# A change to a kernel

A Trainium2 kernel in raw Bass. Each change is traced through the code before it is run; then its result is given, and at the end why.

## The inputs

From the reference program:

~~~python
kernel_name = 'mk_adaln_ffn_d1_seqx_r2_9d275b'
~~~

The reference program's inputs, by name, type and shape:

~~~text
x: float32 [16, 512, 512]
fside_16xSxS_0: float32 [16, 512, 512]
cond_64: float32 [16, 64]
mask_BxS_bk0: bool [16, 512]
L0_cond_g_in: float32 [512]
L0_cond_null_attn_bias: float32 [16]
L0_cond_Wq: float32 [512, 1024]
L0_cond_Wkv: float32 [512, 128]
L0_cond_Wo: float32 [1024, 512]
L0_cond_g_out: float32 [512]
L0_ffn_norm_weight: float32 [512]
L0_ffn_router_weight: float32 [16, 512]
L0_ffn_router_bias: float32 [16]
L0_ffn_fc1_weight: float32 [16, 2048, 512]
L0_ffn_fc1_bias: float32 [16, 2048]
L0_ffn_fc2_weight: float32 [16, 512, 2048]
L0_ffn_fc2_bias: float32 [16, 512]
~~~

## The kernel

This version passes the check below. Parts that the changes do not touch are left out, as marked.

~~~python
from contextlib import ExitStack
import concourse.bass as bass
import concourse.mybir as mybir
from concourse.alu_op_type import AluOpType as ALU
F32 = mybir.dt.float32
F32R = mybir.dt.float32r
BF16 = mybir.dt.bfloat16
# ... lines 8 to 13 stand in the diff
B, S, D = 16, 512, 512
H, DH = 16, 64
E, F = 16, 2048
N = B * S
NT = N // P
QT = S // P
KD = D // P
KO = H * DH // P
CAP = N // E
CT = CAP // P
# ... lines 24 to 29 left out
NONE = NT
KCOLS = 8
DEPTH = 7
# ... lines 33 to 35 left out
ATTEND_SIGNALS = {
# ... lines 37 to 41 left out
    "q_ready": 2, "q_kept": 2, "q_turned": 2, "qT_hi_done": 2, "qT_done": 2, "null_ready": 1, "null_summed": 1,
    "max_begun": 1, "hide_ready": 1, "bias_ready": 4, "scored": 4, "biased": 4, "tile_max": 4, "max_found": 1,
    "max_ready": 1, "max_kept": 1, "alpha_ready": 1, "probs_ready": 4, "pT_turned": 4, "pT_hi_done": 4,
    "pT_done": 4, "sum_kept": 1, "sum_ready": 1, "inv_ready": 1, "weight_ready": 1, "weight_turned": 1,
# ... lines 46 to 52 stand in the diff
        self.eng, self.sem, self.base, self.n = eng, sem, base, 0
    def inc(self, instruction):
        instruction.then_inc(self.sem, 1)
        self.n += 1
    def wait(self):
        self.eng.wait_ge(self.sem, self.base + self.n)
    def step(self, instruction):
        self.inc(instruction)
        self.wait()
def f32(ap):
    return ap.bitcast(F32)
def spread(ap, shape):
    return ap.unsqueeze(len(ap.shape)).to_broadcast(shape)
def alone(eng, passed):
    eng.sem_inc(passed, 1)
def make_lists(nc, ctx, io, keep):
    with ExitStack() as scope:
        def sb(name, shape, dt=F32):
            return scope.enter_context(nc.sbuf_tensor("lists_" + name, shape, dt))
        def sem(name):
            return ctx.enter_context(nc.semaphore("lists_" + name))
# ... lines 74 to 76 left out
        seen = sb("seen", [P, NT])
        seen_pair = sb("seen_pair", [P, NT, QT])
        tri = sb("tri", [P, QT, QT])
        zero = sb("zero", [P, NT * QT])
# ... lines 81 to 102 left out
        with nc.Block() as block:
            @block.sync
            def _(sp):
                sp.dma_start(mask8[:, :], io["mask"].to_broadcast([P, N])).then_inc(mask_in, 16)
# ... lines 107 to 109 left out
                sp.dma_start(keep["null_k"][:, :], io["null_k"].to_broadcast([P, DH])).then_inc(const_in, 16)
                for name in ("g_out", "norm_w"):
                    sp.dma_start(keep[name][:, :], io[name].to_broadcast([P, D])).then_inc(const_in, 16)
                sp.dma_start(keep["null_bias"][:, :], io["null_bias"].to_broadcast([P, H])).then_inc(const_in, 16)
                sp.dma_start(keep["router_b"][:, :], io["router_b"].to_broadcast([P, E])).then_inc(const_in, 16)
# ... lines 115 to 124 left out
            def _(pool):
# ... lines 126 to 140 left out
                pool.affine_select(out=ident[:, :], in_=ident[:, :], compare_op=ALU.not_equal, fill=1.0,
                                   base=0, pattern=[[-1, P]], channel_multiplier=1).then_inc(ident_done, 1)
# ... lines 143 to 147 left out
            def _(act):
                act.wait_ge(mask_in, 16)
                nc.scalar.activation(keep["hidden"][:, 0:NT, :], mask8[:, :].rearrange("p (t j) -> p t j", j=P),
                                     ACT.Copy, bias=MASKED, scale=-MASKED).then_inc(hidden_done, 1)
                act.wait_ge(gain_in, 16)
                for n, (raw, hi, _) in enumerate(splits):
                    act.wait_ge(raw_in[n], 16)
                    for k in range(KD):
                        last = nc.scalar.activation(hi[:, k, :], raw[:, k, :], ACT.Copy, scale=g_col[:, k:k + 1])
                    last.then_inc(hi_done, 1)
                act.wait_ge(hidden_done, 1)
            @block.vector
            def _(dve):
# ... lines 161 to 166 left out
                seen4 = seen[:, :].rearrange("p (b q) -> p b q", q=QT)
                has4 = has[:, :].rearrange("p (b q) -> p b q", q=QT)
                dve.wait_ge(mask_in, 16)
                words = mask8[:, :].bitcast(I32).rearrange("p (t j) -> p t j", j=P // 4)
                step.step(nc.vector.tensor_reduce(has[:, :], words, AX_X, ALU.max))
                step.step(nc.vector.tensor_scalar(has[:, :], has[:, :], 0.0, None, ALU.is_gt))
                step.step(nc.vector.tensor_copy(seen4[:, :, 0], has4[:, :, 0]))
                for q in range(1, QT):
                    step.step(nc.vector.tensor_tensor(seen4[:, :, q], seen4[:, :, q - 1], has4[:, :, q], ALU.max))
                pair5 = seen_pair[:, :, :].rearrange("p (b q) k -> p b q k", q=QT)
                for q in range(QT):
# ... lines 178 to 184 stand in the diff
                step.step(nc.vector.tensor_tensor(begin[:, :], ranks[:, :, QT - 1], begin[:, :], ALU.subtract))
                step.step(nc.vector.tensor_tensor(carry[:, :].rearrange("p (t k) -> p t k", k=QT), ranks,
                                                  spread(begin[:, :], [P, NT, QT]), ALU.subtract))
                step.inc(nc.vector.tensor_scalar(carry[:, :], carry[:, :], 1.0, None, ALU.is_gt))
                dve.wait_ge(iotas_done, 4)
                dve.wait_ge(slots_done, 1)
                step.inc(nc.vector.tensor_scalar(diag[:, :], off_diag[:, :], 0.0, None, ALU.is_equal))
                for a in range(2):
                    step.step(nc.vector.scalar_tensor_tensor(hit_k[:, a, :], rank_k[:, :], slot[:, a:a + 1], pairs,
                                                             ALU.is_equal, ALU.mult))
# ... lines 195 to 215 left out
                step.wait()
# ... lines 217 to 221 left out
def attend(nc, ctx, io, keep):
    with ExitStack() as scope:
        def sb(name, shape, dt=F32):
            return scope.enter_context(nc.sbuf_tensor("attend_" + name, shape, dt))
        signals = keep["signals"]
        counted = [s for group in signals.values() for s in group]
        def sem(name):
            return signals[name][0]
# ... lines 230 to 244 left out
        bias = sb("bias", [P, H, P])
# ... lines 246 to 251 left out
        sums, total, kept_sum = sb("sums", [P, H]), sb("total", [P, 2, H]), sb("kept_sum", [P, H])
# ... lines 253 to 266 left out
        bank = [scope.enter_context(nc.psum_tensor(f"attend_bank{n}", [P, 512], F32)) for n in range(8)]
# ... lines 268 to 299 left out
            sems(n, 2) for n in ("pv_ready", "pv_scaled", "old_scaled", "o_ready", "oT_hi_done", "oT_done"))
        proj_ready, y_ready, y_squared, y_rooted, y_root = (
            sem(n) for n in ("proj_ready", "y_ready", "y_squared", "y_rooted", "y_root"))
# ... lines 303 to 308 stand in the diff
        wo_raw = spread_w[:, :, :, :].rearrange("p w g q -> p (w g q)").rearrange("p (k d) -> p k d", d=D)
        def half_wo(a):
            return slice(a * KO // 2, (a + 1) * KO // 2)
# ... lines 312 to 315 left out
        def turns(eng, body):
# ... lines 317 to 319 left out
            with eng.Fori(0, full) as i:
# ... lines 321 to 323 left out
        def done(eng, signal, n):
            eng.wait_ge(signal, n + 2)
        def free(eng, signal, n):
            eng.wait_ge(signal, n + 1)
        with nc.Block() as block:
            @block.sync
            def _(sp):
# ... lines 331 to 350 left out
                def load_wo(a):
                    if a == 1:
                        sp.wait_ge(wo_done, 2)
                    sp.dma_start(wo_raw, io["wo"][:, half_wo(a), :]).then_inc(wo_in, 16)
                def weights_in(n):
                    if isinstance(n, int) and n == 0:
                        sp.wait_ge(wo_done, 3)
# ... lines 358 to 372 left out
                def fill(j):
                    tiles = slice(j * NT // DEPTH, (j + 1) * NT // DEPTH)
# ... lines 375 to 412 left out
                def shift(n, out, mean, r, ready, signal):
                    done(pool, ready, n)
                    alone(pool, passed)
                    nc.gpsimd.tensor_scalar(out, mean, r, -1.0, ALU.mult, ALU.mult).then_inc(signal, 1)
# ... lines 417 to 636 left out
            def _(dve):
# ... lines 638 to 671 left out
                def begin_max(n):
# ... lines 673 to 677 left out
                    nc.vector.scalar_tensor_tensor(neg_max[:, 0, :], null_dot[:, :], -SCALE, keep["null_bias"][:, :],
                                                   ALU.mult, ALU.add).then_inc(max_begun, 1)
                def add_bias(n, c):
# ... lines 681 to 684 left out
                    nc.vector.scalar_tensor_tensor(flat(sc[:, g, :]), b_s[c][:, :], SCALE, flat(bias[:, g, :]),
                                                   ALU.mult, ALU.add).then_inc(biased[c], 1)
                def highest(n, c):
                    g = slice(c * GH, (c + 1) * GH)
                    done(dve, biased[c], n)
                    free(dve, max_found, n)
                    nc.vector.tensor_reduce(neg_tile[:, g], sc[:, g, :], AX_X, ALU.max, negate=True)\
                        .then_inc(tile_max[c], 1)
                def raise_max(n):
# ... lines 694 to 703 left out
                    nc.vector.tensor_tensor(drop[:, :], neg_new[:, :], old, ALU.subtract).then_inc(max_ready, 1)
# ... lines 705 to 709 left out
                def new_sums(n):
# ... lines 711 to 720 left out
                    nc.vector.tensor_tensor(total[:, 1, :], kept_sum[:, :], sums[:, :], ALU.add).then_inc(sum_ready, 1)
# ... lines 722 to 726 left out
                    nc.vector.tensor_tensor(new[:, 0, :, :], kept_sum[:, :].rearrange("p (g t) -> p g t", t=2),
                                            new[:, 1, :, :], ALU.mult).then_inc(weight_ready, 1)
                def scale_new(n, b):
# ... lines 730 to 732 left out
                    nc.vector.tensor_tensor(flat(spread_w[:, 1, g, :]), b_pv[b][:, :], flat(spread_w[:, 1, g, :]),
                                            ALU.mult).then_inc(pv_scaled[b], 1)
# ... lines 735 to 737 left out
                def out_rows(n):
# ... lines 739 to 741 left out
                    nc.vector.scalar_tensor_tensor(xn[:, :], y[:, :], y_r[:, :], keep["norm_w"][:, :],
                                                   ALU.mult, ALU.mult).then_inc(xn_ready, 1)
                def keep_logits(n):
# ... lines 745 to 747 left out
                    nc.vector.tensor_tensor(flat(keep["logits"][:, bass.ds(at, 1), :]), b_lg[:, 0:E],
                                            keep["router_b"][:, :], ALU.add).then_inc(logits_kept, 1)
                nc.vector.memset(state[:, 1, :, :], 0.0).then_inc(begun, 1)
                nc.vector.memset(total[:, 0, :], 1.0).then_inc(begun, 1)
                nc.vector.memset(total[:, 1, :], 1.0).then_inc(begun, 1)
# ... lines 753 to 758 left out
                nc.vector.tensor_copy(flat(state[:, 0, :, :]), null_col[:, :].to_broadcast([P, KO * P])).then_inc(begun, 1)
                dve.wait_ge(begun, 1 + CONSTANTS)
                def split_wo(a):
# ... lines 762 to 767 stand in the diff
                    if on(-2):
                        begin_max(j - 2)
                    if on(0):
# ... lines 771 to 821 left out
                    if on(-1):
                        query_parts(j - 1, 0)
                    if on(-5):
# ... lines 825 to 830 stand in the diff
                def turned(n, out, source, parts, ready, signal):
                    done(pe, ready, n)
                    for k in range(parts):
                        last = nc.tensor.transpose(out[:, k * P:(k + 1) * P], source(k), ident[:, :])
                    last.then_inc(signal, 1)
                def key_rows(n):
                    turned(n, b_kx, lambda k: k_n[:, k * P:(k + 1) * P], KD, k_normed, kx_turned)
                def query_rows(n):
                    turned(n, b_qx, lambda k: q_n[:, k * P:(k + 1) * P], KD, q_normed, qx_turned)
                def keys_values(n):
                    done(pe, kx_done, n)
                    for k in range(KD):
                        last = matmul3(nc, b_kv[:, 0:3 * DH], (kx_hi[:, k, :], kx_lo[:, k, :]),
                                       (keep["wkv_hi"][:, k, :], keep["wkv_lo"][:, k, :]), k == 0, k == KD - 1)
                    last.then_inc(kv_ready, 1)
                def keys_turned(n):
                    turned(n, b_kT, lambda k: kkv[:, 0:P], 1, kv_kept, k_turned)
                def queries(n, a):
                    done(pe, qx_done, n)
                    cols = slice(a * 512, (a + 1) * 512)
                    for k in range(KD):
                        last = matmul3(nc, b_q[a][:, :], (qx_hi[:, k, :], qx_lo[:, k, :]),
                                       (keep["wq_hi"][:, k, cols], keep["wq_lo"][:, k, cols]), k == 0, k == KD - 1)
                    last.then_inc(q_ready[a], 1)
# ... lines 855 to 857 left out
                def scores(n, c):
                    done(pe, kT_done, n)
                    done(pe, qT_done[c // 2], n)
                    for m in range(GH // 2):
                        g = c * GH // 2 + m
                        last = matmul3(nc, b_s[c][:, 2 * m * P:2 * (m + 1) * P], (qT_hi[:, g, :], qT_lo[:, g, :]),
                                       (flat(kT_hi[:, :, :]), flat(kT_lo[:, :, :])), True, True)
                    last.then_inc(scored[c], 1)
                def probs_turned(n, c):
                    turned(n, b_pT[c], lambda k: sc[:, c * GH + k, :], GH, probs_ready[c], pT_turned[c])
                def products(n, b):
# ... lines 869 to 871 left out
                    for t in range(2):
                        place = slice(DH - t * DH, 3 * DH - t * DH)
                        heads = slice(8 * b + t, 8 * b + 8, 2)
                        last = matmul3(nc, b_pv[b][:, :], (v_hi[:, place], v_lo[:, place]),
                                       (pT_hi[:, heads, :], pT_lo[:, heads, :]), t == 0, t == 1)
                    last.then_inc(pv_ready[b], 1)
# ... lines 878 to 881 left out
                def project(n):
                    if isinstance(n, int) and n == 0:
                        pe.wait_ge(wo_done, 3)
                    done(pe, oT_done[0], n)
                    done(pe, oT_done[1], n)
                    for k in range(KO):
                        last = matmul3(nc, b_o[:, :], (oT_hi[:, k, :], oT_lo[:, k, :]),
                                       (keep["wo_hi"][:, k, :], keep["wo_lo"][:, k, :]), k == 0, k == KO - 1)
                    last.then_inc(proj_ready, 1)
                def rows_turned(n):
                    turned(n, b_xnT, lambda k: xn[:, k * P:(k + 1) * P], KD, xn_ready, xn_turned)
                def logits(n):
                    done(pe, xnT_copied, n)
                    for k in range(KD):
                        last = nc.tensor.matmul(b_lg[:, 0:E], xnT[:, k, :], keep["router_wT"][:, k, :],
                                                start=(k == 0), stop=(k == KD - 1))
                    last.then_inc(logit_ready, 1)
                pe.wait_ge(begun, 1 + CONSTANTS)
                def turn(j, on, upto, edge):
# ... lines 901 to 996 left out
                    if on(-2):
                        if edge:
                            pe.wait_ge(pT_done[2], upto(-3))
                        pe.wait_ge(logits_kept, upto(-7))
# ... lines 1001 to 1033 left out
        with nc.Block() as block:
# ... lines 1035 to 1039 left out
            def _(pool):
                for s in counted[1::4]:
                    pool.sem_clear(s)
            @block.scalar
            def _(act):
                for s in counted[2::4]:
                    act.sem_clear(s)
            @block.vector
            def _(dve):
                for s in counted[3::4]:
                    dve.sem_clear(s)
def route(nc, ctx, io, keep):
# ... lines 1052 to 1086 stand in the diff
        tile_id = sb("tile_id_r", [P, NT])
        part_id = sb("part_id_r", [P, 1])
        source = sb("source", [P, NT])
# ... lines 1090 to 1112 stand in the diff
                pool.iota(same_i[:, :], [[1, P]], base=P, channel_multiplier=-1).then_inc(same_int, 1)
                pool.iota(tile_id[:, :], [[1, NT]], base=0, channel_multiplier=0,
                          allow_small_or_imprecise_dtypes=True).then_inc(iota_ready, 1)
                pool.iota(part_id[:, :], [[1, 1]], base=0, channel_multiplier=1,
                          allow_small_or_imprecise_dtypes=True).then_inc(iota_ready, 1)
                pool.iota(keep["ids_a"][:, :], [[1, 16]], base=0, channel_multiplier=0,
                          allow_small_or_imprecise_dtypes=True).then_inc(iota_ready, 1)
                pool.iota(keep["ids_b"][:, :], [[1, 32]], base=0, channel_multiplier=0,
                          allow_small_or_imprecise_dtypes=True).then_inc(iota_ready, 1)
# ... lines 1122 to 1250 stand in the diff
                step.inc(nc.vector.tensor_copy(keep["pos_a"][:, :, :], pos_p[:, :, :]))
                step.step(nc.vector.tensor_scalar(pos_i[:, :, :], pos_i[:, :, :], 31, None, ALU.bitwise_and))
                step.inc(nc.vector.tensor_copy(keep["pos_b"][:, :, :], pos_i[:, :, :]))
                step.inc(nc.vector.tensor_copy(keep["tile_ids"][:, :], tile_id[:, :]))
                step.inc(nc.vector.tensor_copy(keep["part_id"][:, :], part_id[:, :]))
                step.wait()
            @block.sync
            def _(sp):
# ... lines 1259 to 1261 left out
                sp.dma_start(keep["meta_dram"].rearrange("(t p) c -> p t c", p=P), meta[:, :, :]).then_inc(meta_out, 16)
                sp.wait_ge(meta_out, 16)
def experts(nc, ctx, io, keep):
    HALF = CAP // 2
# ... lines 1266 to 1270 left out
    with ExitStack() as scope:
        def sb(name, shape, dt=F32):
            return scope.enter_context(nc.sbuf_tensor("experts_" + name, shape, dt))
        def sem(name):
            return ctx.enter_context(nc.semaphore("experts_" + name))
        def bank(name):
            return scope.enter_context(nc.psum_tensor("experts_" + name, [P, 512], F32))
# ... lines 1278 to 1308 left out
        rows = sb("rows", [P, CT, D])
# ... lines 1310 to 1325 left out
        meta_in, rows_in, rows_id_ready, next_ready = sem("meta_in"), sem("rows_in"), sem("rows_id_ready"), sem("next_ready")
# ... lines 1327 to 1332 left out
        with nc.Block() as block:
# ... lines 1334 to 1700 left out
            def _(pe):
# ... lines 1702 to 1715 left out
                def product(target, slot, w, side, x, first, last_in):
                    for k in range(2):
# ... lines 1718 to 1721 left out
                        for i, (left, right) in enumerate(((left_hi, right_hi), (left_hi, right_lo), (left_lo, right_hi))):
                            last = nc.tensor.matmul(target[:, 0:HALF], left, right, start=first and k == 0 and i == 0,
                                                    stop=last_in and k == 1 and i == 2, skip_group_check=True)
                    last.then_inc(product_done, 1)
                def fc2(e, q, f, c):
# ... lines 1727 to 1729 left out
                    cols = slice(c * P, (c + 1) * P)
                    last = matmul3(nc, b_y[c][:, :], (h_hi[:, slot, f, cols], h_lo[:, slot, f, cols]),
# ... lines 1732 to 1799 left out
                with pe.Fori(0, E - 1) as e:
                    side = pe.snap(e % 2)
                    for q in range(1, Q):
                        after_c0, after_p4, turned = None, None, None
                        if q in (4, 5):
                            after_c0 = lambda: turn_next(e + 1, (q - 4) * 2, e * Q + q)
                            if q == 5:
                                turned = lambda: pe.wait_ge(t_ready, (e + 1) * 8 + 1)
                            after_p4 = lambda: turn_next(e + 1, (q - 4) * 2 + 1, e * Q + q)
                        elif q == 6:
                            after_c0 = lambda: list_after(e + 2)
                            turned = lambda: pe.wait_ge(t_ready, (e + 1) * 8 + 5)
# ... lines 1812 to 1820 left out
def program(nc, io):
    ctx = ExitStack()
    with ctx:
        def sb(name, shape, dt=F32):
            return ctx.enter_context(nc.sbuf_tensor(name, shape, dt))
# ... lines 1826 to 1832 stand in the diff
            "meta_dram": nc.dram_tensor("meta_dram", [N, META], F32).ap(),
            "weight_dram": nc.dram_tensor("weight_dram", [4 * KO, P], F32).ap(),
            "kl_dram": nc.dram_tensor("kl_dram", [NPAIR, KCOLS], I32).ap(),
        }
        with ExitStack() as scope:
            def sa(name, shape, dt=F32):
                return scope.enter_context(nc.sbuf_tensor(name, shape, dt))
# ... lines 1840 to 1852 left out
            keep["signals"] = {name: [scope.enter_context(nc.semaphore(f"attend_{name}{k}")) for k in range(n)]
# ... lines 1854 to 1904 left out
~~~

## The check

Each version is built for the chip and then run in the instruction-level simulator with its race detector on. The run must end, and the outputs must be finite and agree with the reference within bounds. A version can fail by a data race, a semaphore race, a deadlock, NaN or inf, wrong values, a read of memory that it has not written, or a refusal by the build. The simulator fills memory that was never written with NaN and refuses most reads of bytes that still belong to an earlier tile. The race detector takes semaphore waits and drains, with what follows from them, as order. Queue order serves between TensorE's matmuls and transposes, except in the row-tile case below; on another engine it does not order a compute instruction's write after an earlier compute instruction's read, whatever the distance. It also counts as data races, when nothing orders them, two engines on one PSUM bank and 32-partition quadrant, reads included; two matmuls from different row tiles of one tiling mode into one bank and quadrant; and two Pool instructions in which different Q7 cores both read or both write the same 16 partitions, the cores being counted from each operand's start partition. A wait on an engine's compute instruction covers its earlier compute instructions. Most reads of SBUF or PSUM bytes last written under another tensor's name are refused, padding included.

## Change 1, to the kernel above

~~~diff
--- before.py
+++ after.py
@@ -8,6 +8,8 @@
 I32 = mybir.dt.int32
 U32 = mybir.dt.uint32
 U8 = mybir.dt.uint8
+I16 = mybir.dt.int16
+U16 = mybir.dt.uint16
 ACT = mybir.ActivationFunctionType
 AX_X = mybir.AxisListType.X
 P = 128
@@ -46,7 +48,7 @@
     "weight_copied": 1, "pv_ready": 2, "pv_scaled": 2, "old_scaled": 2, "o_ready": 2, "oT_hi_done": 2,
     "oT_done": 2, "proj_ready": 1, "y_ready": 1, "y_squared": 1, "y_rooted": 1, "y_root": 1, "xn_ready": 1,
     "xn_turned": 1, "xnT_copied": 1, "logit_ready": 1, "logits_kept": 1, "null_in": 1, "begun": 1, "passed": 1,
-    "wo_in": 1, "wo_hi_done": 1, "wo_done": 1,
+    "wo_in": 1, "wo_hi_done": 1, "wo_done": 1, "elsewhere": 1,
 }
 class Count:
     def __init__(self, eng, sem, base=0):
@@ -178,7 +180,7 @@
                     step.step(nc.vector.tensor_tensor(pair5[:, :, q, :], has4,
                                                       tri[:, q, :].unsqueeze(1).to_broadcast([P, B, QT]), ALU.mult))
                 pairs = seen_pair[:, :, :].rearrange("p t k -> p (t k)")
-                step.inc(nc.vector.tensor_copy(keep["seen"][:, :], seen[:, :]))
+                step.inc(nc.vector.tensor_scalar(keep["unseen"][:, :], seen[:, :], -1.0, 1.0, ALU.mult, ALU.add))
                 step.step(nc.vector.tensor_tensor_scan(rank_k[:, :], pairs, zero[:, :], 0.0, ALU.add, ALU.add))
                 ranks = rank_k[:, :].rearrange("p (t k) -> p t k", k=QT)
                 step.step(nc.vector.tensor_reduce(begin[:, :], seen_pair[:, :, :], AX_X, ALU.add))
@@ -303,6 +305,7 @@
         xn_ready, xn_turned, xnT_copied, logit_ready, logits_kept = (
             sem(n) for n in ("xn_ready", "xn_turned", "xnT_copied", "logit_ready", "logits_kept"))
         wo_in, wo_hi_done, wo_done = sem("wo_in"), sem("wo_hi_done"), sem("wo_done")
+        elsewhere = sem("elsewhere")
         null_in, begun, passed = sem("null_in"), sem("begun"), sem("passed")
         CONSTANTS = 9
         ident, half = keep["ident"], keep["half"]
@@ -762,6 +765,15 @@
                     dve.wait_ge(wo_hi_done, a + 2)
                     nc.vector.tensor_tensor(keep["wo_lo"][:, half_wo(a), :], wo_raw, f32(keep["wo_hi"][:, half_wo(a), :]),
                                             ALU.subtract).then_inc(wo_done, 1)
+                def logits_elsewhere(n):
+                    done(dve, logits_kept, n)
+                    spare = bias[:, 0:NT * E // P, :].rearrange("p h j -> p (h j)").rearrange("p (t e) -> p t e", e=E)
+                    nc.vector.tensor_tensor(spare, keep["logits"][:, NONE, :].unsqueeze(1).to_broadcast([P, NT, E]),
+                                            spread(keep["unseen"][:, :], [P, NT, E]), ALU.mult).then_inc(elsewhere, 1)
+                    dve.wait_ge(elsewhere, 1)
+                    nc.vector.tensor_tensor(keep["logits"][:, 0:NT, :], keep["logits"][:, 0:NT, :], spare, ALU.add)\
+                        .then_inc(elsewhere, 1)
+                    dve.wait_ge(elsewhere, 2)
                 def turn(j, on, upto, edge):
                     if edge and on(0) and 0 < j < 3:
                         split_wo(j - 1)
@@ -825,6 +837,8 @@
                         out_stats(j - 5)
                     if on(-7):
                         keep_logits(j - 7)
+                    if edge and not on(-3) and on(-4):
+                        logits_elsewhere(j - 7)
                 turns(dve, turn)
             @block.tensor
             def _(pe):
@@ -1052,35 +1066,55 @@
     J = NT // (P // E)
     L = P // E
     W = J * P
+    HW = W // 2
+    ROUNDS = 16
+    HALVES = ROUNDS // 2
+    CUT = 384
+    UNIT = 2.0 ** -16
     with ExitStack() as scope:
+        scope.enter_context(nc.allow_low_precision(reason="counts are whole numbers up to 1024"))
         def sb(name, shape, dt=F32):
             return scope.enter_context(nc.sbuf_tensor("route_" + name, shape, dt))
         def sem(name):
             return ctx.enter_context(nc.semaphore("route_" + name))
         def bank(name):
             return scope.enter_context(nc.psum_tensor("route_" + name, [P, 512], F32))
-        lg = sb("lg", [P, J, L, E])
-        gate = sb("gate", [P, J, L, E])
-        stand_in = sb("stand_in", [P, J, L, E])
-        unseen = sb("unseen", [P, NT])
+        gate = sb("gate", [P, NT, E])
         row_max = sb("row_max", [P, NT])
         row_sum = sb("row_sum", [P, NT])
+        none_sum = sb("none_sum", [P, NT])
+        lg = sb("lg", [P, J, L, E])
         val = sb("val", [P, W])
-        flag = sb("flag", [P, W])
+        mirror = sb("mirror", [P, W], I32)
+        key = sb("key", [P, W], I32)
+        low = sb("low", [P, W])
+        rest = sb("rest", [P, W])
+        reached_d = sb("reached_d", [P, W + CUT], BF16)
+        reached_a = sb("reached_a", [P, W + W - CUT], BF16)
+        count_d = sb("count_d", [P, 4], F32R)
+        count_a = sb("count_a", [P, 4], F32R)
+        none4 = sb("none4", [P, 4])
+        ladder = sb("ladder", [P, 4])
+        bound = sb("bound", [P, 4])
+        limit = [sb("limit_hi", [P, 4]), sb("limit_lo", [P, 4])]
+        next_limit = sb("next_limit", [P, 4])
+        met = sb("met", [P, 4])
+        steps = sb("steps", [P, 1])
+        base = sb("base", [P, 1])
+        found = [sb("found_hi", [P, 1]), sb("found_lo", [P, 1])]
         greater = sb("greater", [P, W])
         equal = sb("equal", [P, W])
-        rank = sb("rank", [P, W])
+        rank_g = sb("rank_g", [P, W])
+        rank_e = sb("rank_e", [P, W])
+        place_e = sb("place_e", [P, W])
+        flag = sb("flag", [P, W])
         zero = sb("zero", [P, W])
-        count = sb("count", [P, 1])
-        cand = sb("cand", [P, 1], I32)
-        undo = sb("undo", [P, 1], I32)
-        bit_f = sb("bit_f", [P, 1])
-        bit_i = sb("bit_i", [P, 1], I32)
-        need = sb("need", [P, 1])
+        share = sb("share", [P, 1])
         same_i = sb("same_i", [P, P], I32)
         same = sb("same", [P, P])
+        same_r = sb("same_r", [P, P], F32R)
+        same_h = sb("same_h", [P, P], F32R)
         before = sb("before", [P, P])
-        taken = sb("taken", [P, J, L, E])
         pos_f = sb("pos_f", [P, EP, NT])
         pos_i = sb("pos_i", [P, EP, NT], I32)
         pos_p = sb("pos_p", [P, EP, NT], I32)
@@ -1090,23 +1124,29 @@
         meta = sb("meta", [P, NT, META])
         b_val = [bank("b_val0"), bank("b_val1")]
         b_pos = [bank("b_pos0"), bank("b_pos1")]
-        b_cnt, b_gt, b_eq, b_sel = bank("b_cnt"), bank("b_gt"), bank("b_eq"), bank("b_sel")
-        lg_ready, val_turned, val_ready = sem("lg_ready"), sem("val_turned"), sem("val_ready")
+        b_met, b_gt, b_eq = bank("b_met"), bank("b_gt"), bank("b_eq")
+        lg_ready = sem("lg_ready")
+        val_turned, val_ready, key_ready, low_ready = sem("val_turned"), sem("val_ready"), sem("key_ready"), sem("low_ready")
         iota_ready, same_int, same_ready, before_ready = (
             sem("iota_ready"), sem("same_int"), sem("same_ready"), sem("before_ready"))
-        counted, summed, exp_ready, shifted = sem("counted"), sem("summed"), sem("exp_ready"), sem("shifted")
-        gt_counted, eq_counted, sel_counted = sem("gt_counted"), sem("eq_counted"), sem("sel_counted")
-        gt_summed, eq_summed, sel_summed = sem("gt_summed"), sem("eq_summed"), sem("sel_summed")
+        counted_d, counted_a, summed = sem("counted_d"), sem("counted_a"), sem("summed")
+        limit_ready, next_ready, met_ready, rest_ready = (
+            sem("limit_ready"), sem("next_ready"), sem("met_ready"), sem("rest_ready"))
+        shifted, exp_ready = sem("shifted"), sem("exp_ready")
+        gt_ranked, eq_ranked, gt_summed, eq_summed = (
+            sem("gt_ranked"), sem("eq_ranked"), sem("gt_summed"), sem("eq_summed"))
         pos_ready, pos_turned, meta_ready, meta_out = (
             sem("pos_ready"), sem("pos_turned"), sem("meta_ready"), sem("meta_out"))
-        r_step, r_bit = sem("r_step"), sem("r_bit")
-        BITS, UNROLL = 31, 10
-        def by_tile(ap):
-            return ap.rearrange("p (l j) e -> p j l e", j=J)
-        def by_tile1(ap):
-            return ap.rearrange("p (l j) -> p j l", j=J)
-        def over_experts(ap):
-            return by_tile1(ap).unsqueeze(3).to_broadcast([P, J, L, E])
+        r_step, r_soft = sem("r_step"), sem("r_soft")
+        by_row = keep["logits"][:, 0:NT, :].rearrange("p (l j) e -> p j l e", j=J)
+        high = key[:, :].bitcast(I16).rearrange("p (w two) -> p w two", two=2)[:, :, 1]
+        low_bits = key[:, :].bitcast(U16).rearrange("p (w two) -> p w two", two=2)[:, :, 0]
+        def searched(r):
+            return high if r < HALVES else rest[:, :]
+        def step_of(r):
+            return 4.0 ** (HALVES - 1 - r) if r < HALVES else UNIT * 4.0 ** (ROUNDS - 1 - r)
+        def limits(r):
+            return limit[0] if r < HALVES else limit[1]
         with nc.Block() as block:
             @block.gpsimd
             def _(pool):
@@ -1122,129 +1162,192 @@
                 pool.memset(zero[:, :], 0.0).then_inc(iota_ready, 1)
                 pool.memset(meta[:, :, :], 0.0).then_inc(iota_ready, 1)
                 pool.memset(pos_f[:, E:EP, :], -1.0).then_inc(iota_ready, 1)
+                pool.memset(share[:, :], -(CAP + 1.0) / L).then_inc(iota_ready, 1)
                 pool.wait_ge(same_ready, 1)
                 pool.affine_select(out=before[:, :], in_=same[:, :], compare_op=ALU.is_gt, fill=0.0, base=0,
                                    pattern=[[1, P]], channel_multiplier=-1).then_inc(before_ready, 1)
             @block.tensor
             def _(pe):
-                pe.wait_ge(lg_ready, 1)
                 for j in range(J):
+                    if j % 4 == 0:
+                        pe.wait_ge(lg_ready, j // 4 + 1)
                     last = nc.tensor.transpose(b_val[j // 4][:, (j % 4) * P:(j % 4 + 1) * P],
                                                lg[:, j, :, :].rearrange("p l e -> p (l e)"), keep["ident"][:, :])
-                last.then_inc(val_turned, 1)
-                pe.wait_ge(same_ready, 1)
-                with pe.Fori(0, BITS + 1) as i:
-                    pe.wait_ge(counted, i + 1)
-                    nc.tensor.matmul(b_cnt[:, 0:1], same[:, :], count[:, :], start=True, stop=True).then_inc(summed, 1)
-                pe.wait_ge(gt_counted, 1)
-                nc.tensor.matmul(b_gt[:, 0:1], same[:, :], count[:, :], start=True, stop=True).then_inc(gt_summed, 1)
+                    if j % 4 == 3:
+                        last.then_inc(val_turned, 1)
+                pe.wait_ge(same_ready, 3)
+                for r in range(ROUNDS):
+                    pe.wait_ge(counted_a, 2 * (r + 1))
+                    nc.tensor.matmul(b_met[:, 0:4], same_h[:, :], count_a[:, :], start=True, stop=False)
+                    pe.wait_ge(counted_d, 2 * (r + 1))
+                    nc.tensor.matmul(b_met[:, 0:4], same_r[:, :], count_d[:, :], start=False, stop=True).then_inc(summed, 1)
                 pe.wait_ge(before_ready, 1)
-                pe.wait_ge(eq_counted, 1)
-                nc.tensor.matmul(b_eq[:, 0:1], before[:, :], rank[:, W - 1:W], start=True, stop=True).then_inc(eq_summed, 1)
-                pe.wait_ge(sel_counted, 1)
-                nc.tensor.matmul(b_sel[:, 0:1], before[:, :], rank[:, W - 1:W], start=True, stop=True).then_inc(sel_summed, 1)
-                pe.wait_ge(pos_ready, 1)
+                pe.wait_ge(iota_ready, 8)
+                nc.tensor.matmul(b_gt[:, 0:1], same[:, :], share[:, :], start=True, stop=False)
+                nc.tensor.matmul(b_eq[:, 0:1], same[:, :], share[:, :], start=True, stop=False)
+                pe.wait_ge(gt_ranked, 1)
+                nc.tensor.matmul(b_gt[:, 0:1], before[:, :], rank_g[:, W - 1:W], start=False, stop=True).then_inc(gt_summed, 1)
+                nc.tensor.matmul(b_eq[:, 0:1], same[:, :], rank_g[:, W - 1:W], start=False, stop=False)
+                pe.wait_ge(eq_ranked, 1)
+                nc.tensor.matmul(b_eq[:, 0:1], before[:, :], rank_e[:, W - 1:W], start=False, stop=True).then_inc(eq_summed, 1)
                 for j in range(J):
+                    if j % 4 == 0:
+                        pe.wait_ge(pos_ready, j // 4 + 1)
                     last = nc.tensor.transpose(b_pos[j // 4][:, (j % 4) * P:(j % 4 + 1) * P],
                                                flag[:, j * P:(j + 1) * P], keep["ident"][:, :])
-                last.then_inc(pos_turned, 1)
+                    if j % 4 == 3:
+                        last.then_inc(pos_turned, 1)
             @block.scalar
             def _(act):
-                act.wait_ge(val_turned, 1)
                 for a in range(2):
-                    last = nc.scalar.activation(val[:, a * 512:(a + 1) * 512], b_val[a][:, :], ACT.Copy)
-                last.then_inc(val_ready, 1)
-                act.wait_ge(shifted, 1)
-                nc.scalar.activation(gate[:, :, :, :], gate[:, :, :, :], ACT.Exp).then_inc(exp_ready, 1)
+                    act.wait_ge(val_turned, a + 1)
+                    nc.scalar.activation(val[:, a * HW:(a + 1) * HW], b_val[a][:, :], ACT.Copy).then_inc(val_ready, 1)
+                act.wait_ge(key_ready, 2)
+                for r in range(ROUNDS):
+                    act.wait_ge(limit_ready, r + 1)
+                    for k, cols, out in ((1, slice(0, W), slice(0, W)), (3, slice(CUT, W), slice(W, 2 * W - CUT))):
+                        nc.scalar.activation(reached_a[:, out], searched(r)[:, cols], ACT.Sign, bias=limits(r)[:, k:k + 1],
+                                             scale=-1.0, accum_out=count_a[:, k:k + 1]).then_inc(counted_a, 1)
+                    if r == 1:
+                        nc.scalar.activation(low[:, :], low_bits, ACT.Copy, scale=UNIT).then_inc(low_ready, 1)
+                    elif r == 6:
+                        act.wait_ge(shifted, 4)
+                        nc.scalar.activation(gate[:, :, :], gate[:, :, :], ACT.Exp).then_inc(exp_ready, 1)
             @block.vector
             def _(dve):
                 step = Count(dve, r_step)
-                logits = by_tile(keep["logits"][:, 0:NT, :])
-                none = keep["logits"][:, NONE, :].unsqueeze(1).unsqueeze(1).to_broadcast([P, J, L, E])
-                step.step(nc.vector.tensor_scalar(unseen[:, :], keep["seen"][:, :], -1.0, 1.0, ALU.mult, ALU.add))
-                step.inc(nc.vector.tensor_tensor(lg[:, :, :, :], logits, over_experts(keep["seen"][:, :]), ALU.mult))
-                step.step(nc.vector.tensor_tensor(stand_in[:, :, :, :], none, over_experts(unseen[:, :]), ALU.mult))
-                nc.vector.tensor_tensor(lg[:, :, :, :], lg[:, :, :, :], stand_in[:, :, :, :], ALU.add).then_inc(lg_ready, 1)
+                soft = Count(dve, r_soft)
+                def tiles(a, n):
+                    return slice(a * NT // n, (a + 1) * NT // n)
+                rows = lg[:, :, :, :].rearrange("p j l e -> p (j l) e")
+                def highest(a):
+                    soft.inc(nc.vector.tensor_reduce(row_max[:, tiles(a, 2)], rows[:, tiles(a, 2), :], AX_X, ALU.max))
+                def shift(a):
+                    soft.wait()
+                    t = tiles(a, 4)
+                    nc.vector.tensor_tensor(gate[:, t, :], rows[:, t, :], spread(row_max[:, t], [P, NT // 4, E]),
+                                            ALU.subtract).then_inc(shifted, 1)
+                def total(a):
+                    dve.wait_ge(exp_ready, 1)
+                    t = tiles(a, 2)
+                    soft.inc(nc.vector.tensor_reduce(row_sum[:, t], gate[:, t, :], AX_X, ALU.add))
+                def invert():
+                    soft.wait()
+                    soft.inc(nc.vector.reciprocal(row_sum[:, :], row_sum[:, :]))
+                def normalise(a):
+                    soft.wait()
+                    t = tiles(a, 4)
+                    soft.inc(nc.vector.tensor_tensor(gate[:, t, :], gate[:, t, :], spread(row_sum[:, t], [P, NT // 4, E]),
+                                                     ALU.mult))
+                def rows_of_tiles():
+                    dve.wait_ge(iota_ready, 8)
+                    soft.inc(nc.vector.tensor_scalar(source[:, :], tile_id[:, :], -1.0, float(NONE), ALU.mult, ALU.add))
+                    soft.wait()
+                    soft.inc(nc.vector.tensor_tensor(source[:, :], source[:, :], keep["unseen"][:, :], ALU.mult))
+                beside = {0: (highest, 0), 1: (highest, 1), 2: (shift, 0), 3: (shift, 1), 4: (shift, 2), 5: (shift, 3),
+                          8: (total, 0), 9: (total, 1), 10: (invert,), 11: (normalise, 0), 12: (normalise, 1),
+                          13: (normalise, 2), 14: (normalise, 3), 15: (rows_of_tiles,)}
+                def search(r):
+                    last_hi, last_lo = r == HALVES - 1, r == ROUNDS - 1
+                    now, data = limits(r), searched(r)
+                    dve.wait_ge(limit_ready, r + 1)
+                    for k, cols, out in ((2, slice(0, W), slice(0, W)), (3, slice(0, CUT), slice(W, W + CUT))):
+                        nc.vector.tensor_scalar(reached_d[:, out], data[:, cols], now[:, k:k + 1], None, ALU.is_ge, ALU.add,
+                                                accum_out=count_d[:, k:k + 1]).then_inc(counted_d, 1)
+                    if last_hi or last_lo:
+                        nc.vector.tensor_scalar(base[:, :], now[:, 0:1], step_of(r) / 2, None, ALU.add).then_inc(next_ready, 1)
+                    else:
+                        nc.vector.tensor_scalar(next_limit[:, :], ladder[:, :], step_of(r + 1), now[:, 0:1],
+                                                ALU.mult, ALU.add).then_inc(next_ready, 1)
+                    if r in beside:
+                        task, *which = beside[r]
+                        task(*which)
+                    dve.wait_ge(summed, r + 1)
+                    nc.vector.scalar_tensor_tensor(met[:, :], b_met[:, 0:4], 0.0, bound[:, :], ALU.add, ALU.is_ge,
+                                                   accum_out=steps[:, :]).then_inc(met_ready, 1)
+                    dve.wait_ge(next_ready, r + 1)
+                    dve.wait_ge(met_ready, r + 1)
+                    if last_hi or last_lo:
+                        step.step(nc.vector.scalar_tensor_tensor(found[r // HALVES][:, :], steps[:, :], step_of(r), base[:, :],
+                                                                 ALU.mult, ALU.add))
+                    else:
+                        nc.vector.scalar_tensor_tensor(now[:, :], steps[:, :].to_broadcast([P, 4]), step_of(r),
+                                                       next_limit[:, :], ALU.mult, ALU.add).then_inc(limit_ready, 1)
+                for a in range(2):
+                    js = slice(a * J // 2, (a + 1) * J // 2)
+                    nc.vector.tensor_copy(lg[:, js, :, :], by_row[:, js, :, :]).then_inc(lg_ready, 1)
                 dve.wait_ge(same_int, 1)
                 step.step(nc.vector.tensor_scalar(same_i[:, :], same_i[:, :], E - 1, None, ALU.bitwise_and))
                 nc.vector.tensor_scalar(same[:, :], same_i[:, :], 0.0, None, ALU.is_equal).then_inc(same_ready, 1)
-                dve.wait_ge(lg_ready, 1)
-                rows = lg[:, :, :, :].rearrange("p j l e -> p (j l) e")
-                gates = gate[:, :, :, :].rearrange("p j l e -> p (j l) e")
-                step.step(nc.vector.tensor_reduce(row_max[:, :], rows, AX_X, ALU.max))
-                nc.vector.tensor_tensor(gates, rows, spread(row_max[:, :], [P, NT, E]), ALU.subtract).then_inc(shifted, 1)
-                def reach(limit):
-                    nc.vector.tensor_scalar(flag[:, :], val[:, :], limit, None, ALU.is_ge, ALU.add,
-                                            accum_out=count[:, :]).then_inc(counted, 1)
-                dve.wait_ge(val_ready, 1)
-                reach(0.0)
-                step.inc(nc.vector.memset(bit_f[:, :], float(1 << BITS)))
-                step.inc(nc.vector.memset(bit_i[:, :], 1 << (BITS - 1)))
-                dve.wait_ge(summed, 1)
-                step.step(nc.vector.tensor_scalar(undo[:, :], b_cnt[:, 0:1], float(CAP), -1.0, ALU.is_lt, ALU.mult))
-                nc.vector.tensor_scalar(cand[:, :], undo[:, :], 1 << (BITS - 1), None, ALU.bitwise_xor)\
-                    .then_inc(r_bit, 1)
-                def next_bit(i):
-                    dve.wait_ge(r_bit, 1 + i * 4)
-                    reach(cand[:, :].bitcast(F32))
-                    nc.vector.tensor_scalar(bit_f[:, :], bit_f[:, :], 0.5, None, ALU.mult).then_inc(r_bit, 1)
-                    nc.vector.tensor_scalar(bit_i[:, :], bit_i[:, :], 1, None, ALU.logical_shift_right).then_inc(r_bit, 1)
-                    dve.wait_ge(summed, i + 2)
-                    dve.wait_ge(r_bit, 1 + i * 4 + 2)
-                    nc.vector.tensor_scalar(undo[:, :], b_cnt[:, 0:1], float(CAP), bit_f[:, :], ALU.is_lt, ALU.mult)\
-                        .then_inc(r_bit, 1)
-                    dve.wait_ge(r_bit, 1 + i * 4 + 3)
-                    nc.vector.scalar_tensor_tensor(cand[:, :], undo[:, :], bit_i[:, :], cand[:, :],
-                                                   ALU.bitwise_xor, ALU.bitwise_xor).then_inc(r_bit, 1)
-                with dve.Fori(0, BITS // UNROLL) as i:
-                    for n in range(UNROLL):
-                        next_bit(i * UNROLL + n)
-                for n in range(BITS // UNROLL * UNROLL, BITS):
-                    next_bit(n)
-                dve.wait_ge(r_bit, 1 + BITS * 4)
-                limit = cand[:, :].bitcast(F32)
-                nc.vector.tensor_scalar(greater[:, :], val[:, :], limit, None, ALU.is_gt, ALU.add,
-                                        accum_out=count[:, :]).then_inc(gt_counted, 1)
-                step.step(nc.vector.tensor_scalar(equal[:, :], val[:, :], limit, None, ALU.is_equal))
-                dve.wait_ge(iota_ready, 7)
-                nc.vector.tensor_tensor_scan(rank[:, :], equal[:, :], zero[:, :], 0.0, ALU.add, ALU.add)\
-                    .then_inc(eq_counted, 1)
+                step.inc(nc.vector.memset(none4[:, :], 0.0))
+                for k in range(4):
+                    step.inc(nc.vector.memset(ladder[:, k:k + 1], float(k)))
+                step.inc(nc.vector.memset(bound[:, 0:1], 3.0e38))
+                step.inc(nc.vector.memset(bound[:, 1:2], CAP - L * W / 2.0))
+                step.inc(nc.vector.memset(bound[:, 2:3], float(CAP)))
+                step.inc(nc.vector.memset(bound[:, 3:4], CAP - L * (W - CUT) / 2.0))
+                dve.wait_ge(same_ready, 1)
+                nc.vector.tensor_copy(same_r[:, :], same[:, :]).then_inc(same_ready, 1)
+                nc.vector.tensor_scalar(same_h[:, :], same[:, :], -0.5, None, ALU.mult).then_inc(same_ready, 1)
+                step.wait()
+                step.inc(nc.vector.tensor_copy(count_d[:, :], none4[:, :]))
+                step.inc(nc.vector.tensor_copy(count_a[:, :], none4[:, :]))
+                step.inc(nc.vector.tensor_scalar(limit[1][:, :], ladder[:, :], step_of(HALVES), -UNIT / 2,
+                                                 ALU.mult, ALU.add))
+                step.wait()
+                nc.vector.tensor_scalar(limit[0][:, :], ladder[:, :], step_of(0), -32768.5,
+                                        ALU.mult, ALU.add).then_inc(limit_ready, 1)
+                for a in range(2):
+                    cols = slice(a * HW, (a + 1) * HW)
+                    dve.wait_ge(val_ready, a + 1)
+                    step.step(nc.vector.tensor_scalar(mirror[:, cols], val[:, cols].bitcast(I32), 31, 0x7FFFFFFF,
+                                                      ALU.arith_shift_right, ALU.bitwise_and))
+                    nc.vector.tensor_tensor(key[:, cols], mirror[:, cols], val[:, cols].bitcast(I32), ALU.bitwise_xor)\
+                        .then_inc(key_ready, 1)
+                dve.wait_ge(key_ready, 2)
+                for r in range(HALVES):
+                    search(r)
+                dve.wait_ge(low_ready, 1)
+                nc.vector.scalar_tensor_tensor(rest[:, :], high, found[0][:, :], low[:, :], ALU.subtract, ALU.add)\
+                    .then_inc(limit_ready, 1)
+                for r in range(HALVES, ROUNDS):
+                    search(r)
+                edge = found[1]
+                step.step(nc.vector.tensor_scalar(greater[:, :], rest[:, :], edge[:, :], None, ALU.is_gt))
+                nc.vector.tensor_tensor_scan(rank_g[:, :], greater[:, :], zero[:, :], 0.0, ALU.add, ALU.add)\
+                    .then_inc(gt_ranked, 1)
+                step.step(nc.vector.tensor_scalar(equal[:, :], rest[:, :], edge[:, :], None, ALU.is_equal))
+                nc.vector.tensor_tensor_scan(rank_e[:, :], equal[:, :], zero[:, :], 0.0, ALU.add, ALU.add)\
+                    .then_inc(eq_ranked, 1)
                 dve.wait_ge(gt_summed, 1)
-                step.step(nc.vector.tensor_scalar(need[:, :], b_gt[:, 0:1], -1.0, float(CAP), ALU.mult, ALU.add))
+                step.inc(nc.vector.scalar_tensor_tensor(flag[:, :], rank_g[:, :], b_gt[:, 0:1], greater[:, :],
+                                                        ALU.add, ALU.mult))
                 dve.wait_ge(eq_summed, 1)
-                step.step(nc.vector.tensor_tensor(need[:, :], need[:, :], b_eq[:, 0:1], ALU.subtract))
-                step.step(nc.vector.scalar_tensor_tensor(flag[:, :], rank[:, :], need[:, :], equal[:, :],
-                                                         ALU.is_le, ALU.mult))
-                step.step(nc.vector.tensor_tensor(flag[:, :], flag[:, :], greater[:, :], ALU.add))
-                nc.vector.tensor_tensor_scan(rank[:, :], flag[:, :], zero[:, :], 0.0, ALU.add, ALU.add)\
-                    .then_inc(sel_counted, 1)
-                dve.wait_ge(exp_ready, 1)
-                step.step(nc.vector.tensor_reduce(row_sum[:, :], gates, AX_X, ALU.add))
-                step.step(nc.vector.reciprocal(row_sum[:, :], row_sum[:, :]))
-                step.inc(nc.vector.tensor_tensor(gates, gates, spread(row_sum[:, :], [P, NT, E]), ALU.mult))
-                dve.wait_ge(sel_summed, 1)
-                nc.vector.scalar_tensor_tensor(flag[:, :], rank[:, :], b_sel[:, 0:1], flag[:, :], ALU.add, ALU.mult)\
-                    .then_inc(pos_ready, 1)
-                step.step(nc.vector.tensor_scalar(source[:, :], tile_id[:, :], -float(NONE), None, ALU.add))
-                step.step(nc.vector.tensor_tensor(source[:, :], source[:, :], keep["seen"][:, :], ALU.mult))
-                step.step(nc.vector.tensor_scalar(source[:, :], source[:, :], float(NONE), float(P), ALU.add, ALU.mult))
+                step.step(nc.vector.scalar_tensor_tensor(place_e[:, :], rank_e[:, :], b_eq[:, 0:1], equal[:, :],
+                                                         ALU.add, ALU.mult))
+                for a in range(2):
+                    cols = slice(a * HW, (a + 1) * HW)
+                    nc.vector.tensor_tensor(flag[:, cols], flag[:, cols], place_e[:, cols], ALU.add).then_inc(pos_ready, 1)
+                step.step(nc.vector.tensor_tensor(source[:, :], source[:, :], tile_id[:, :], ALU.add))
+                step.step(nc.vector.tensor_scalar(source[:, :], source[:, :], float(P), None, ALU.mult))
                 step.inc(nc.vector.tensor_scalar(meta[:, :, E].bitcast(I32), source[:, :], part_id[:, :], None, ALU.add))
-                dve.wait_ge(pos_turned, 1)
+                soft.wait()
                 for a in range(2):
+                    dve.wait_ge(pos_turned, a + 1)
+                    held = gate[:, tiles(a, 2), :].rearrange("p t e -> p (t e)")
+                    step.inc(nc.vector.scalar_tensor_tensor(held, b_pos[a][:, :], 0.0, held, ALU.is_lt, ALU.mult))
                     turned = b_pos[a][:, :].rearrange("p (j l e) -> p j l e", l=L, e=E)
-                    js = slice(a * J // 2, (a + 1) * J // 2)
-                    step.inc(nc.vector.tensor_scalar(taken[:, js, :, :], turned, 0.0, None, ALU.is_gt))
                     for j in range(J // 2):
                         out = pos_f[:, 0:E, :].rearrange("p e (l j) -> p j l e", j=J)[:, a * J // 2 + j, :, :]
-                        step.inc(nc.vector.tensor_scalar(out, turned[:, j, :, :], -1.0, None, ALU.add))
+                        step.inc(nc.vector.tensor_scalar(out, turned[:, j, :, :], float(CAP), None, ALU.add))
                 step.wait()
-                step.step(nc.vector.tensor_tensor(gate[:, :, :, :], gate[:, :, :, :], taken[:, :, :, :], ALU.mult))
-                step.step(nc.vector.tensor_reduce(row_sum[:, :], gates, AX_X, ALU.add))
-                step.step(nc.vector.tensor_scalar(row_max[:, :], row_sum[:, :], 0.0, None, ALU.is_equal))
-                step.step(nc.vector.tensor_tensor(row_sum[:, :], row_sum[:, :], row_max[:, :], ALU.add))
+                step.step(nc.vector.tensor_reduce(row_sum[:, :], gate[:, :, :], AX_X, ALU.add))
+                step.step(nc.vector.tensor_scalar(none_sum[:, :], row_sum[:, :], 0.0, None, ALU.is_equal))
+                step.step(nc.vector.tensor_tensor(row_sum[:, :], row_sum[:, :], none_sum[:, :], ALU.add))
                 step.step(nc.vector.reciprocal(row_sum[:, :], row_sum[:, :]))
-                nc.vector.tensor_tensor(meta[:, :, 0:E].rearrange("p (l j) e -> p j l e", j=J), gate[:, :, :, :],
-                                        row_sum[:, :].rearrange("p (j l) -> p j l", j=J).unsqueeze(3)
+                nc.vector.tensor_tensor(meta[:, :, 0:E].rearrange("p (l j) e -> p j l e", j=J),
+                                        gate[:, :, :].rearrange("p (j l) e -> p j l e", l=L),
+                                        row_sum[:, :].rearrange("p (j l) -> p j l", l=L).unsqueeze(3)
                                         .to_broadcast([P, J, L, E]), ALU.mult).then_inc(meta_ready, 1)
                 step.step(nc.vector.tensor_copy(pos_i[:, :, :], pos_f[:, :, :]))
                 step.step(nc.vector.tensor_scalar(pos_p[:, :, :], pos_i[:, :, :], 5, None, ALU.arith_shift_right))
@@ -1826,7 +1929,7 @@
         keep = {
             "ident": sb("ident", [P, P]),
             "logits": sb("logits", [P, NT + 1, E]),
-            "seen": sb("seen_tiles", [P, NT]),
+            "unseen": sb("unseen_tiles", [P, NT]),
             "x_copied": ctx.enter_context(nc.semaphore("x_copied")),
             "xn_filled": ctx.enter_context(nc.semaphore("xn_filled")),
             "xn_dram": nc.dram_tensor("xn_dram", [(NT + 1) * P, D], F32).ap(),
~~~

### Trace

1. The diff, in order.
 - I16 and U16 names are added.
 - `ATTEND_SIGNALS` gains `"elsewhere": 1`.
 - In `make_lists`, `keep["unseen"]` = 1 - seen replaces `keep["seen"]`.
 - In `attend`, the handle `elsewhere` is added, then `logits_elsewhere` on DVE, which uses `bias` as scratch and `keep["logits"]` in place.
 - That function is called from one edge turn after `keep_logits`.
 - `route` is rewritten: the 31-round bit search becomes 16 rounds of base 4 on integer keys, shared by ACT and DVE. PSUM banks are `b_val` x2, `b_pos` x2, `b_met`, `b_gt`, `b_eq`. The positions are recoded.
 - In `program`, `unseen_tiles` replaces `seen_tiles`.

2. `unseen`. `step.inc(nc.vector.tensor_scalar(keep["unseen"][:, :], seen[:, :], -1.0, 1.0, ...))` reads `seen`, which earlier `step.step` calls have finished. The next `step.step` waits for a count that includes it. The shape [P, 64] is the same as before. This closes.

3. Search arithmetic. N = 8192, NT = 64, J = 8, L = 8, W = 1024, CAP = 512. Round 0 uses limits -32768.5 + k*16384 over the signed high half. Half-integer limits never equal an integer, so Sign sums to (#below - #above). Times -0.5 and summed over the group, this is count - 4096, and `bound[:, 1:2]` is 512 - 4096. Column 3 joins 384 DVE columns with 640 ACT columns, offset 8*640/2, which matches its bound. Column 0 has bound 3e38 and is never met. Round 7 has step 1 and `base` adds 0.5, so `found_hi` is an integer. Rounds 8 to 15 run from 0.25 down to 2^-16 on `rest`. Large `rest` values round, but stay outside [0, 1). The search is sound.

4. Search order. `limit_ready` is 1 before round 0, 8 after round 6, 9 after `rest`, and 16 after round 14; round 15 waits for 16. `counted_a` and `counted_d` reach 2(r+1) per round. Can the next round's matmul overwrite `b_met` while DVE reads it? That matmul waits for ACT counts, which wait for `limit_ready`, which DVE raises only after waiting on `met_ready`. The rewrite of `now` follows `summed`, which follows both engines' counting reads, and the waits on `next_ready` and `met_ready`, which follow DVE's read for `next_limit`. Columns 0 and 1 of `count_d`, and 0 and 2 of `count_a`, are filled from `none4`. No gap here.

5. Positions. `share` summed over 8 partitions is -513, so ranks 1 to 512 give flags -512 to -1, and adding 512 gives 0 to 511. An unselected element gives 512 or more, whose `>> 5` is at least 16, outside `ids_a` (0 to 15). `iota_ready` counts four iotas, `zero`, `meta`, `pos_f`, `share`: 8, matching the waits. The scans use `zero` after round 15's `rows_of_tiles` has waited for 8. Seven PSUM banks fit in eight. `route` gives no fault so far.

6. Where the fill runs. `edge and not on(-3) and on(-4)` selects the single drain turn in which stage 3 is finished and stage 4 is not. `keep_logits(j - 7)` has just been issued, and `done(dve, logits_kept, n)` waits for it. Later turns can still store rows. A later seen row simply overwrites its own row, where the addend is zero. Whether the NONE row is already stored depends on list order and on lines left out, so nothing is claimed from it. Likewise the initial contents of unseen rows are set in lines left out.

7. `logits_elsewhere`, the two instructions. The first writes `spare` and increments `elsewhere`; then `dve.wait_ge(elsewhere, 1)`; then a `tensor_tensor` reads all of `spare`. Both are on DVE. The Trainium skill's VectorE page says that the drain between DVE instructions does not make a same-engine read-after-write safe. So everything rests on whether a value of 1 can be met only by the first instruction. What does `elsewhere` hold beforehand?

8. The base value of these signals, from the printed lines. `done` waits for `n + 2` and `free` for `n + 1`: with n = 0 the first completion brings the count to 2, so the signal starts at 1. Is that only for the looped signals? `dve.wait_ge(begun, 1 + CONSTANTS)` puts a 1 under a one-off signal too. `wo_done` is sharper: `split_wo(a)` increments it once per half, at a = 0 and a = 1, only on `edge` turns with `0 < j < 3`. Yet `weights_in` and `project` wait for `wo_done, 3`, and `load_wo(1)` waits for `wo_done, 2` before loading the half that makes the second increment. From 0 the first would never be met and the second would block itself. `wo_done` therefore starts at 1, as does `wo_hi_done`, waited on as `a + 2`.

9. Does `elsewhere` get the same start? It is declared in the same `ATTEND_SIGNALS`, from which `keep["signals"]` is made. `counted = [s for group in signals.values() for s in group]` takes every entry without a filter, and the closing block clears slices of it. The instruction giving the initial 1 is in lines left out, but one-off entries (`begun`, `wo_done`, `wo_hi_done`) have it alongside the looped ones, so it goes by table entry. `elsewhere` then begins at 1.

10. The values by hand. Start: 1. The first product is issued and will make it 2. `dve.wait_ge(elsewhere, 1)` is met at once by the initial 1. The addition is issued while the product, 64*16 = 1024 elements per partition, may still be writing `spare`. `dve.wait_ge(elsewhere, 2)` is then met by the product alone, so the addition may also be unfinished when the queue goes on. Hence the read of `spare` has no order after its write, on every schedule. The later `keep_logits` writes to `keep["logits"]` also get no order after the addition from this wait.

11. Could another wait between the two close it? No instruction or wait other than `dve.wait_ge(elsewhere, 1)` stands between them. That leaves the pair open.

12. Weighing. The reworked `route` traces clean on order and arithmetic. The fault met first is in `attend`, before `route` runs: the addition in `logits_elsewhere` reads `spare` with a wait one too low for a signal that starts at 1. The race detector should report that read against the product's write before wrong values could be compared. The remaining doubt is the unseen line that sets the initial values.

Verdict before the run: it fails with a data race (chance of passing: 14 in 100).

### Result

The version failed with a data race.

~~~text
RaceCondition: Single-core race (core 0)
READ(attend_bias) without proper synchronization with prior op WRITE(attend_bias) which is DVE instruction #736, but this READ is only synchronized with DVE instructions through #735.
Prior Instruction I-5220 : DVE TensorTensor wait:S[attend_logits_kept0]>=R[DVE_tmp_4724] out=[dt.float32@attend_bias_set:[[2048, 128], [1, 1024]]] in=[dt.float32@logits_set+1024:[[1040, 128], [0, 64], [1, 16]], dt.float32@unseen_tiles_set:[[64, 128], [1, 64], [0, 16]]] op=AluOpType.mult  update:S[attend_elsewhere0]++1
Current Instruction I-5222 : DVE TensorTensor wait:S[attend_elsewhere0]>=1 out=[dt.float32@logits_set:[[1040, 128], [1, 1024]]] in=[dt.float32@logits_set:[[1040, 128], [1, 1024]], dt.float32@attend_bias_set:[[2048, 128], [1, 1024]]] op=AluOpType.add  update:S[attend_elsewhere0]++1
~~~

## Trying a fix

Steps 7 to 11 found it: DVE instruction #736 is the product I-5220, writing `attend_bias`; I-5222 reads it after `S[attend_elsewhere0]>=1`, while synchronized with DVE instructions only through #735. Both new waits rise by one, to 2 and 3.

~~~diff
--- before.py
+++ after.py
@@ -771,8 +771,8 @@
                     nc.vector.tensor_tensor(spare, keep["logits"][:, NONE, :].unsqueeze(1).to_broadcast([P, NT, E]),
                                             spread(keep["unseen"][:, :], [P, NT, E]), ALU.mult).then_inc(elsewhere, 1)
-                    dve.wait_ge(elsewhere, 1)
+                    dve.wait_ge(elsewhere, 2)
                     nc.vector.tensor_tensor(keep["logits"][:, 0:NT, :], keep["logits"][:, 0:NT, :], spare, ALU.add)\
                         .then_inc(elsewhere, 1)
-                    dve.wait_ge(elsewhere, 2)
+                    dve.wait_ge(elsewhere, 3)
                 def turn(j, on, upto, edge):
                     if edge and on(0) and 0 < j < 3:
~~~

From 1, the product makes 2 and the addition 3, so each wait now needs its own producer. A count of 3 would deadlock only if the signal started at 0, which the message argues against. The hidden risks are the initial contents of unseen rows, whether row `NONE` is stored by that turn, and a fault in the rewritten `route`, which traced clean. Passing is the likelier outcome. Chance of passing: 83 in 100.

The patched version passed the check.

The run confirms that waits of 2 and 3 end the reported race and that neither blocks; it does not cover a chip, since the patched version was not run on one. The patch cures the fault: each wait now needs the increment just before it. It adds no order beyond what the change meant and gives up no part of it. Both waits were tested together, so neither is proven alone. The printed lines show no other place to mend.

## Why change 1 failed

The deciding rule is from the VectorE page of the Trainium skill: the DVE drain that follows each op does not make a same-engine read-after-write safe; here a wait that needs the product's own increment, or an explicit drain, was needed between the two. Before the change, the stand-in product and its sum stood in `route`, where `step.step` waited for the product's own increment on a count that starts at 0.

Whether a chip would read stale data is unclear. The page measured stale scalars and a stale tail; here 1024 elements are read in the order of writing, and neither version was run on a chip. The order is missing all the same.

The trace in hindsight. Steps 8 to 10 decided it, and they hold. Step 9 rested on the left-out line that sets the initial values; the message and the pass with both waits raised by one bear it out. Step 6 left the fill's list order and the initial rows open; the patched version keeps that code, so the check found no fault there. The same pass supports the closing of steps 3 to 5 on `route` for the checker. Step 10's second fault, the later wait met by the product alone, is not named by the message; the patched version does not have it, as that wait is now 3.

To carry over. When a semaphore is added to a table whose entries start at a nonzero value, recount every wait from that start, using the table's other one-off entries to find it. A wait that is already true without the producer's increment orders nothing after that producer, even between two adjacent VectorE instructions.
